# A change to a kernel

A Trainium2 kernel in raw Bass for eight cores. Each change is traced through the code before it is run; then its result is given, and at the end why.

## The inputs

From the reference program:

~~~python
kernel_name = 'mk_recurrent_d2_jaxref_r8_0f5d6e'
~~~

The reference program's inputs, by name, type and shape, before any split over the cores:

~~~text
L0_attn_x: float32 [2, 1024, 128]
L0_attn_w_qkv: float32 [384, 128]
L0_attn_w_out: float32 [128, 128]
L0_attn_b_out: float32 [128]
L0_ffn_gamma1: float32 [128]
L0_ffn_Wq: float32 [128, 128]
L0_ffn_bq: float32 [128]
L0_ffn_Wdown: float32 [128, 64]
L0_ffn_bdown: float32 [64]
L0_ffn_Wup: float32 [64, 256]
L0_ffn_bup: float32 [256]
L0_ffn_Wo: float32 [128, 128]
L0_ffn_bo: float32 [128]
L0_ffn_gamma2: float32 [128]
L0_ffn_Wg: float32 [128, 8]
L0_ffn_bg: float32 [8]
L0_ffn_We: float32 [8, 128, 128]
L1_attn_Wq: float32 [128, 128]
L1_attn_Aq: float32 [128, 8]
L1_attn_Bq: float32 [8, 128]
L1_attn_Wk: float32 [128, 128]
L1_attn_Ak: float32 [128, 8]
L1_attn_Bk: float32 [8, 128]
L1_attn_Wv: float32 [128, 128]
L1_attn_Av: float32 [128, 8]
L1_attn_Bv: float32 [8, 128]
L1_attn_Wp: float32 [128, 128]
L1_ffn_ln1_g: float32 [128]
L1_ffn_ln1_b: float32 [128]
L1_ffn_w1: float32 [512, 128]
L1_ffn_b1: float32 [512]
L1_ffn_ln2_g: float32 [512]
L1_ffn_ln2_b: float32 [512]
L1_ffn_w2: float32 [128, 512]
L1_ffn_b2: float32 [128]
~~~

## The kernel

This version passes the check below. Parts that the changes do not touch are left out, as marked.

~~~python
import concourse.bass as bass
from concourse import mybir
from contextlib import ExitStack
F32 = mybir.dt.float32
BF16 = mybir.dt.bfloat16
ALU = mybir.AluOpType
ACT = mybir.ActivationFunctionType
AX = mybir.AxisListType
NCORES = 8
B, N, D, H = 2, 1024, 128, 16
HD = D // H
P = 128
NT = N // P
PIECES = 2
QT = PIECES
TP = NT // PIECES
W = TP * P
SHARE = NCORES // B
L = 64
E = 8
HID = 512
HC = HID // P
R = 8
QUAD = 4
NQ = H // QUAD
OUT = HD + 1
BANK = 512
LIN = BANK // (D + H)
PARTS = 3
BLOCK = PARTS * HD
ROW_ALIBI = PARTS * BLOCK
ROW_MAX = ROW_ALIBI + PARTS
ROWS = ROW_MAX + 2 * PARTS
# ... lines 34 to 40 stand in the diff
LN_EPS = 1e-5
RMS_EPS = 1e-6
LOWEST = -3.0e38
ROUND = 1.5 * 2 ** 23
A_IDENT, A_LIN, A_WQ, A_MASK, A_PICK = 0, P, P + 3 * D, P + 4 * D, P + 4 * D + H
A_V = A_PICK + QUAD * OUT
V_G1, V_G2, V_BO, V_LN1G, V_LN1B, V_LN2G, V_LN2B = 0, 1, 2, 3, 4, 5, 5 + HC
V_COLS = 5 + 2 * HC
# ... lines 49 to 53 left out
M_IDENT, M_KQ, M_QK = 0, P, P + MASKED
M_COLS = M_QK + W
BIAS_ROWS = 32 * (PARTS - 1) + 1
def need(eng, sem, n):
    if n > 0:
        eng.wait_ge(sem, n)
def mixer_kernel(nc, a, out):
    with ExitStack() as c:
        def sb(name, shape, dt=F32):
            return c.enter_context(nc.sbuf_tensor(name, shape, dt))
# ... lines 64 to 73 left out
        cols = w_a[:, A_V:A_V + V_COLS]
# ... lines 75 to 84 left out
        pick = w_a[:, A_PICK:A_PICK + QUAD * OUT]
        masks = sb("masks", [P, M_COLS], BF16)
        ident_bf = masks[:, M_IDENT:M_IDENT + P]
        mask_kq = masks[:, M_KQ:M_KQ + MASKED]
        mask_qk = masks[:, M_QK:M_QK + W]
# ... lines 90 to 116 left out
        prod = sb("prod", [P, 2, 2, H * H * HD])
# ... lines 118 to 136 left out
        y_sb = sb("y_sb", [P, QT, D])
        gy = sb("gy", [P, QT, D])
        sgy = sb("sgy", [P, QT, D])
# ... lines 140 to 142 left out
        vr1 = sb("vr1", [P, QT])
        rln1 = sb("rln1", [P, QT])
        parts_q = sb("parts_q", [P, PARTS, QT * P], BF16)
        parts_k = sb("parts_k", [P, PIECES, PARTS, W], BF16)
        b_qkv = sb("b_qkv", [P, 3 * D + E])
        qa = sb("qa", [ROWS, QT, H, P], BF16)
        ka = sb("ka", [ROWS, PIECES, H, W], BF16)
        vg = sb("vg", [P, NT, H, 32])
        m = sb("m", [P, len(PASSES), H])
        mpart = sb("mpart", [P, 2, PARTS, OCT], BF16)
        mrest = sb("mrest", [P, 2, 2, OCT])
# ... lines 154 to 160 stand in the diff
        o_sb = sb("o_sb", [P, QT, D])
        asum = sb("asum", [P, 2])
        mean = sb("mean", [P, 2])
        inv = sb("inv", [P, 2])
# ... lines 165 to 167 left out
        be2_rep = sb("be2_rep", [P, HC, P])
        hst6 = sb("hst6", [P, QT, 6])
        hmv = sb("hmv", [P, QT, 2])
        hve = sb("hve", [P, QT])
# ... lines 172 to 179 stand in the diff
        p_B = psum("p_B", 1)
        p_F = psum("p_F", 1)
        p_C = psum("p_C", 1)
        p_M = psum("p_M", 2)
        p_X = psum("p_X", 1)
        p_S = psum("p_S", 2)
        t_o, t_x2, c_x2, c_g = (
            p_F[:, 0:P], p_F[:, P:2 * P], p_F[:, 2 * P:3 * P], p_F[:, 3 * P + 1:3 * P + 1 + E])
# ... lines 188 to 194 stand in the diff
        m_bank = (p_M[:, 0:BANK], p_M[:, BANK:2 * BANK])
        x_in = [sem(f"x_in{i}") for i in range(2)]
        wa_in, bq_in, lin_in, wb_in, wc_in, ops_in = sem("wa_in"), sem("bq_in"), sem("lin_in"), sem("wb_in"), sem("wc_in"), sem("ops_in")
# ... lines 198 to 207 left out
        projB, qkv_ok, p1_ok, s1_ok, mx_ok, sub_ok, exp_ok, sum_ok, rs_ok, p2_ok, or_ok, on_ok = (sem(n) for n in (
            "projB", "qkv_ok", "p1_ok", "s1_ok", "mx_ok", "sub_ok", "exp_ok", "sum_ok", "rs_ok", "p2_ok", "or_ok", "on_ok"))
# ... lines 210 to 218 left out
        stored_q = [sem(f"stored_q{i}") for i in range(QT)]
        stored_k = [sem(f"stored_k{i}") for i in range(PIECES)]
        rows_q = [sem(f"rows_q{i}") for i in range(QT)]
        rows_k = [[sem(f"rows_k{i}_{g}") for g in range(NQ)] for i in range(PIECES)]
# ... lines 223 to 226 left out
        m_in = [sem(f"m_in{i}") for i in range(UNITS // OCT)]
        e_ps, e_ok, pv_ps, o_evac, out_ps, rd_ok, o_norm = (sem(n) for n in (
            "e_ps", "e_ok", "pv_ps", "o_evac", "out_ps", "rd_ok", "o_norm"))
        mall_ok, fac_d, fac_ok, both_ok = sem("mall_ok"), sem("fac_d"), sem("fac_ok"), sem("both_ok")
# ... lines 231 to 233 left out
        EARLY, LATE, L1W, OPS = 3, 2, 3, 4 + TP
        STEPS = NT + 6
        GROUPS = [(0, 2), (2, NT)]
        T_GROUPS = [(0, 2), (2, TP), (TP, NT)]
        LIN_GROUPS = [(t, min(t + LIN, NT)) for t in range(0, NT, LIN)]
# ... lines 239 to 245 stand in the diff
        def stats_group(t):
            return 0 if t < GROUPS[0][1] else 1
        def t_group(t):
            return [t < hi for _, hi in T_GROUPS].index(True)
        def rows_at(t):
            return slice(t * P, (t + 1) * P)
        Q0, K0, Q1, K1 = range(2 * PIECES)
        def split_parts(n):
            return parts_q[:, :, rows_at(n // 2)] if n in (Q0, Q1) else parts_k[:, n // 2]
        def split_width(n):
            return P if n in (Q0, Q1) else W
        def split_bank(n):
            return (p_B if n == K1 else s_bank[1])[:, 0:split_width(n)]
        BANK_ORDER = []
        for u in range(UNITS):
            BANK_ORDER.append(("unit", u))
            if u > 0 and u % OCT == 0:
                BANK_ORDER.append(("maxima", u // OCT - 1))
        BANK_ORDER.append(("maxima", UNITS // OCT - 1))
        def unit_bank(u):
            return s_bank[BANK_ORDER.index(("unit", u)) % 2]
        def maxima_bank(oct_):
            return s_bank[BANK_ORDER.index(("maxima", oct_)) % 2][0:PARTS * OCT, 0:P // 2].bitcast(BF16)
        def wait_bank(eng, kind, i):
            k = BANK_ORDER.index((kind, i))
            if k >= 2:
                before, j = BANK_ORDER[k - 2]
                if before == "unit":
# ... lines 274 to 282 stand in the diff
            first = GROUPS[0][1]
            sp.dma_start(x_sb[:, 0:first, :], x_d[:, 0:first, :]).then_inc(x_in[0], 16)
            sp.dma_start(down[:], a["down"]).then_inc(wa_in, 16)
            sp.dma_start(x_sb[:, first:NT, :], x_d[:, first:NT, :]).then_inc(x_in[1], 16)
# ... lines 287 to 294 left out
            sp.dma_start(ident_bf, masks_d[:, 0:P]).then_inc(ops_in, 16)
            for k in range(TP):
                sp.dma_start(mask_kq[:, AT[k]:AT[k] + WIDTH[k]],
                             masks_d[:, P + k * P + FIRST_Q[k]:P + (k + 1) * P]).then_inc(ops_in, 16)
            sp.dma_start(mask_qk, masks_d[:, P + W:P + 2 * W]).then_inc(ops_in, 16)
            sp.dma_start(ka[ROW_ALIBI:ROWS], a["k_rows"].bitcast(BF16)).then_inc(ops_in, 16)
            sp.dma_start(qa[ROW_ALIBI:ROW_MAX].rearrange("r q h t -> r (q h t)"),
                         a["q_rows"].bitcast(BF16).rearrange("r h n -> r (h n)")).then_inc(ops_in, 16)
            def store_query(qt, part):
                sp.wait_ge((part1, part2, part3)[part], 2 * qt + 1)
                for copy in range(PARTS):
                    sp.dma_start(split_q[qt, part, copy], parts_q[:, part, rows_at(qt)]).then_inc(stored_q[qt], 16)
            def load_query(qt):
                sp.wait_ge(stored_q[qt], 16 * PARTS * PARTS)
                sp.dma_start(qa[0:ROW_ALIBI, qt].rearrange("r h t -> r (h t)"),
                             split_q[qt].rearrange("a c (d h) t -> (a c d) (h t)", d=HD)).then_inc(rows_q[qt], 16)
            def store_key(piece, part):
                sp.wait_ge((part1, part2, part3)[part], 2 * piece + 2)
                sp.dma_start(split_k[piece, part], parts_k[:, piece, part]).then_inc(stored_k[piece], 16)
            def load_key(piece, g):
                sp.wait_ge(stored_k[piece], 16 * PARTS)
                heads = slice(g * QUAD, (g + 1) * QUAD)
                src = split_k[piece].rearrange("a (d h) t -> (a d) h t", d=HD)[:, heads].rearrange("r h t -> r (h t)")
                for block in range(PARTS):
# ... lines 319 to 326 stand in the diff
                                 mrows[part * OCT:(part + 1) * OCT, oct_ % 2, :]).then_inc(m_in[oct_], 16)
            def store_output(qt):
                sp.wait_ge(y1_ok, qt + 1)
                sp.dma_start(out_t[:, qt, :], sgy[:, qt, :]).then_inc(out_done, 16)
            def all_stored():
                sp.wait_ge(out_done, 16 * QT)
            out_t = out.rearrange("(k p) d -> p k d", p=P)
            for part in range(PARTS):
                store_query(0, part)
            load_query(0)
            for part in range(PARTS):
                store_key(0, part)
            for g in range(NQ):
                load_key(0, g)
            for part in range(PARTS):
# ... lines 342 to 344 left out
            for part in range(PARTS):
                store_key(1, part)
            for g in range(NQ):
# ... lines 348 to 354 left out
        def _(v):
# ... lines 356 to 361 left out
            def statistics(group):
# ... lines 363 to 370 left out
                nc.vector.tensor_scalar(ve[:, lo:hi], mv[:, lo:hi, 1], LN_EPS, None, ALU.add).then_inc(ve_ok, 1)
                if group > 0:
                    nc.vector.tensor_scalar(nm[:, lo:hi], mv[:, lo:hi, 0], -1.0, None, ALU.mult).then_inc(nm_ok, 1)
# ... lines 374 to 421 left out
            def output_bias_parts():
# ... lines 423 to 425 left out
                for part in range(PARTS):
                    row = b_parts[32 * part:32 * part + 1]
# ... lines 428 to 432 left out
            def linear_quotients(group):
# ... lines 434 to 444 left out
                for j in range(n):
                    last = nc.vector.tensor_tensor(lin[:, b, j * D:(j + 1) * D].rearrange("p (h m) -> p h m", m=HD),
# ... lines 447 to 542 left out
            def ternary_weights():
# ... lines 544 to 546 left out
                for n in range(2):
                    nc.vector.tensor_scalar(w[n], w[n], inv[:, n:n + 1], ROUND, ALU.mult, ALU.add).then_inc(w1_v, 1)
# ... lines 549 to 551 left out
                for n in range(2):
                    nc.vector.tensor_scalar(w[n], w[n], 1.0, mean[:, n:n + 1], ALU.min, ALU.mult).then_inc(w1_v, 1)
            def ffn_bias(part):
                at, wide = (0, HID) if part == 0 else (HID, D)
                v.wait_ge(w1_ps, 3 + part)
                nc.vector.tensor_tensor(b_ffn[:, at:at + wide], p_X[:, 0:wide], b_ffn[:, at:at + wide], ALU.add).then_inc(w1_v, 1)
            def split_rest(n):
                v.wait_ge(part1, n + 1)
                nc.vector.tensor_tensor(split_bank(n), split_bank(n), split_parts(n)[:, 0], ALU.subtract).then_inc(rest_ok, 1)
            def split_last(n):
                parts = split_parts(n)
                v.wait_ge(part2, n + 1)
                nc.vector.tensor_tensor(parts[:, 2], split_bank(n), parts[:, 1], ALU.subtract).then_inc(part3, 1)
            def second_norm_factor():
                v.wait_ge(ve1_ok, TP + 1)
                nc.vector.reciprocal(vr1[:], ve1[:].rearrange("p (q t) -> p q t", t=TP)[:, :, 0]).then_inc(vr1_ok, 1)
                v.wait_ge(vr1_ok, 1)
                nc.vector.tensor_tensor(vr1[:], vr1[:], mv1[:].rearrange("p (q t) c -> p q t c", t=TP)[:, :, 0, 1], ALU.mult).then_inc(vr1_ok, 1)
                v.wait_ge(vr1_ok, 2)
                nc.vector.tensor_scalar(vr1[:], vr1[:], LN_EPS, None, ALU.add).then_inc(vr1_ok, 1)
            def hidden(qt):
                v.wait_ge(r_ln1, 1)
                v.wait_ge(ph_ok, qt + 1)
                v.wait_ge(w1_v, 11)
                v.wait_ge(so_ps, len(LIN_GROUPS))
                nc.vector.scalar_tensor_tensor(h[:, qt, :], p_X[:], rln1[:, qt:qt + 1],
                                               b_ffn[:, 0:HID], ALU.mult, ALU.add).then_inc(h_ok, 1)
            def hidden_statistics(qt):
                v.wait_ge(gelu_ok, qt + 1)
                nc.vector.bn_stats(hst6[:, qt, :], h[:, qt, :]).then_inc(hst, 1)
                v.wait_ge(hst, 3 * qt + 1)
                nc.vector.bn_aggr(hmv[:, qt, :], hst6[:, qt, :]).then_inc(hst, 1)
                v.wait_ge(hst, 3 * qt + 2)
                nc.vector.tensor_scalar(hve[:, qt:qt + 1], hmv[:, qt, 1:2], LN_EPS, None, ALU.add).then_inc(hst, 1)
            def keep_y():
                v.wait_ge(y_ps, 1)
                nc.vector.tensor_tensor(y_sb[:], p_X[:, 0:QT * D].rearrange("p (s d) -> p s d", d=D),
                                        b_ffn[:, HID:HID + D].unsqueeze(1).broadcast_to([P, QT, D]),
                                        ALU.add).then_inc(y_ok, 1)
            def silu_y():
# ... lines 592 to 602 stand in the diff
            def piece_factors():
                v.wait_ge(s_max, UNITS)
                nc.vector.tensor_tensor(m_all[:], m[:, 1, :], m[:, 2, :], ALU.max).then_inc(mall_ok, 1)
                v.wait_ge(mall_ok, 1)
# ... lines 607 to 631 stand in the diff
                v.wait_ge(gy_ok, 1)
                nc.vector.scalar_tensor_tensor(sgy[:, qt, :], p_B[:, 2 * P:3 * P], 0.5, gy[:, qt, :],
                                               ALU.mult, ALU.mult).then_inc(sgy_ok, 1)
                v.wait_ge(sgy_ok, qt + 1)
                nc.vector.tensor_tensor(sgy[:, qt, :], sgy[:, qt, :], x_sb[:, qt * TP, :], ALU.add).then_inc(y1_ok, 1)
# ... lines 637 to 652 left out
            for n in range(1, STEPS):
# ... lines 654 to 707 left out
                if n == 8:
                    split_rest(Q0)
# ... lines 710 to 714 left out
                    linear_quotients(1)
                if live(n - 5):
                    shift1(n - 5)
# ... lines 718 to 750 stand in the diff
        @block.tensor
        def _(pe):
            def fold_weights():
# ... lines 754 to 757 left out
                nc.tensor.matmul(p_F[:, 0:2 * D], b_down_rep[:], down[:, D:3 * D], start=True, stop=True).then_inc(prep_ps, 1)
            def transposes(group):
                need(pe, xT_ok, group)
# ... lines 761 to 767 left out
            def linear_projections(chunk):
                pe.wait_ge(xT_ok, chunk + 2)
                pe.wait_ge(lin_in, 16)
                need(pe, ql_ok, 2 * chunk)
                need(pe, vl_ok, chunk)
                nc.tensor.matmul(m_bank[0], w_a[:, A_LIN:A_LIN + D], xT[:, chunk * W:(chunk + 1) * W], start=True, stop=True).then_inc(lq_ps, 1)
                for j in range(TP):
                    last = nc.tensor.matmul(p_S[:, j * 2 * D:(j + 1) * 2 * D], xT[:, rows_at(chunk * TP + j)],
                                            w_a[:, A_LIN + D:A_LIN + 3 * D], start=True, stop=True)
                last.then_inc(lkv_ps, 1)
            def key_values(chunk):
                pe.wait_ge(ql_ok, 2 * chunk + 2)
                pe.wait_ge(vl_ok, chunk + 1)
                for t in range(chunk * TP, (chunk + 1) * TP):
                    last = nc.tensor.matmul(m_bank[1][:, 0:D + 1], kl[:, t, :], vl[:, t, :],
                                            start=(t == 0), stop=(t == NT - 1))
                if chunk == PIECES - 1:
                    last.then_inc(kv_ps, 1)
            def linear_numerators(group):
# ... lines 787 to 789 left out
                for t in range(lo, hi):
                    last = nc.tensor.matmul(s_bank[group % 2][:, (t - lo) * (D + H):(t - lo + 1) * (D + H)],
                                            ql_T[:, rows_at(t)], bdks[:], start=True, stop=True)
                last.then_inc(nd_ps, 1)
            def linear_transposes(group):
                lo, hi = LIN_GROUPS[group]
                pe.wait_ge(lin_ok, group + 1)
                for j in range(hi - lo):
                    last = nc.tensor.transpose(s_bank[group % 2][:, j * P:(j + 1) * P],
                                               lin[:, group % 2, j * D:(j + 1) * D], ident)
                last.then_inc(lin_T_ps, 1)
            def linear_output(group):
# ... lines 802 to 807 left out
                for j in range(hi - lo):
                    last = nc.tensor.matmul(s_bank[group % 2][:, j * D:(j + 1) * D], lin[:, group % 2, j * P:(j + 1) * P],
# ... lines 810 to 817 left out
            def layer1_weights():
# ... lines 819 to 824 left out
                for n in range(3):
                    last = nc.tensor.matmul(p_F[:, n * D:(n + 1) * D], lora[:, 0, n * D:(n + 1) * D],
# ... lines 827 to 843 left out
            def experts(t):
# ... lines 845 to 848 left out
                for k in range(2):
                    last = nc.tensor.matmul(m_bank[k], x2_T[:, t % 2, :],
# ... lines 851 to 855 left out
            def sum_scores(t, part):
# ... lines 857 to 859 left out
                for d in range(part * HD // 2, (part + 1) * HD // 2):
                    last = nc.tensor.matmul(c_sc.rearrange("p (h g) -> p h g", g=H), ident, products[:, d],
# ... lines 862 to 874 left out
            def project_queries(qt):
# ... lines 876 to 878 left out
                pe.wait_ge(x1T_ok, TP * qt + 1)
                nc.tensor.matmul(split_bank(2 * qt), w_c[:, C_QKV:C_QKV + D], x1T[:, rows_at(TP * qt)], start=True, stop=True).then_inc(kq_ps, 1)
            def project_keys(piece):
                pe.wait_ge(part3, 2 * piece + 1)
                need(pe, on_ok, NT if piece == 1 else 0)
                pe.wait_ge(x1T_ok, TP * (piece + 1))
                nc.tensor.matmul(split_bank(2 * piece + 1), w_c[:, C_QKV + D:C_QKV + 2 * D], x1T[:, piece * W:(piece + 1) * W],
                                 start=True, stop=True).then_inc(kq_ps, 1)
            def ffn_bias(part):
# ... lines 888 to 892 left out
                for k in range(HC):
                    last = nc.tensor.matmul(p_X[:, 0:D], be2_rep[:, k, :], w_c[:, C_W2 + k * D:C_W2 + (k + 1) * D],
                                            start=(k == 0), stop=(k == HC - 1))
                last.then_inc(w1_ps, 1)
            def hidden(qt):
                pe.wait_ge(w1_s, 5)
                pe.wait_ge(w1_v, 11)
                pe.wait_ge(vg_ok, NT)
                need(pe, h_ok, qt)
                nc.tensor.matmul(p_X[:], x1T[:, rows_at(TP * qt)], w1g[:], start=True, stop=True).then_inc(ph_ok, 1)
            def transpose_hidden(qt):
                pe.wait_ge(h_ok, QT)
                need(pe, hT_ok, qt)
                pe.wait_ge(hn_ok, qt + 1)
                for k in range(HC):
                    last = nc.tensor.transpose(p_X[:, k * P:(k + 1) * P], h[:, qt, k * P:(k + 1) * P], ident)
                last.then_inc(hn_T, 1)
            def second():
                pe.wait_ge(hT_ok, QT)
                for qt in range(QT):
                    for k in range(HC):
                        last = nc.tensor.matmul(p_X[:, qt * D:(qt + 1) * D], hT[:, qt, k * P:(k + 1) * P], w2g[:, k, :],
# ... lines 915 to 921 stand in the diff
                pe.wait_ge(ops_in, 16 * OPS)
                pe.wait_ge(so_ok, len(LIN_GROUPS))
                pe.wait_ge(part3, Q1 + 1)
                wait_bank(pe, "unit", u)
                nc.tensor.matmul(unit_bank(u), qa[0:ROW_MAX, qt, head], ka[0:ROW_MAX, piece, head, :],
                                 start=True, stop=True).then_inc(s_ps, 1)
            def transpose_maxima(oct_):
                pe.wait_ge(ops_in, 16 * OPS)
# ... lines 930 to 981 stand in the diff
                need(pe, of_ok, qt)
                nc.tensor.transpose(p_B[:, P:2 * P], o_sb[:, qt, :], ident).then_inc(of_ps, 1)
            def last_projection(qt):
                pe.wait_ge(of_ok, qt + 1)
                need(pe, sgy_ok, qt)
                nc.tensor.matmul(p_B[:, 2 * P:3 * P], of_T[:, qt, :], w_c[:, C_WP:C_WP + D], start=True, stop=True).then_inc(sp_ps, 1)
            def scores(lo, hi):
                for u in range(lo, hi):
                    unit_scores(u)
                    if u > 0 and u % OCT == 0:
                        transpose_maxima(u // OCT - 1)
# ... lines 993 to 1001 left out
            for n in range(1, STEPS):
# ... lines 1003 to 1056 left out
                    linear_numerators(1)
                if n == 4:
                    linear_transposes(0)
                if live(n - 3):
# ... lines 1061 to 1085 stand in the diff
            last_projection(1)
        @block.scalar
        def _(s):
            s.dma_start(w_a[:, A_WQ:A_COLS], a["w_a"][:, A_WQ:A_COLS]).then_inc(wa_in, 16)
# ... lines 1090 to 1100 left out
            def copy_xT(group):
                lo, hi = T_GROUPS[group]
                s.wait_ge(xs_T, hi)
                nc.scalar.copy(xT[:, lo * P:hi * P], p_X[:, 0:(hi - lo) * P]).then_inc(xT_ok, 1)
            def linear_exps(chunk):
# ... lines 1106 to 1108 left out
                nc.scalar.activation(mn[:, 0, :], m_bank[0], ACT.Relu, scale=-1.0).then_inc(mn_ok, 1)
# ... lines 1110 to 1112 left out
                nc.scalar.copy(vl[:, chunk * TP:(chunk + 1) * TP, 0:D], k_ps[:, :, 1, :]).then_inc(vl_ok, 1)
                s.wait_ge(mn_ok, 2 * chunk + 1)
                nc.scalar.activation(mn[:, 0, :], mn[:, 0, :], ACT.Exp, scale=-1.0).then_inc(ex_ok, 1)
                s.wait_ge(mn_ok, 2 * chunk + 2)
                nc.scalar.activation(mn[:, 1, :], mn[:, 1, :], ACT.Exp, scale=-1.0).then_inc(ex_ok, 1)
            def copy_linT(group):
                lo, hi = LIN_GROUPS[group]
                s.wait_ge(lin_T_ps, group + 1)
                nc.scalar.copy(lin[:, group % 2, 0:(hi - lo) * P], s_bank[group % 2][:, 0:(hi - lo) * P]).then_inc(linT_ok, 1)
# ... lines 1122 to 1126 left out
            def softmax_exp(t):
                s.wait_ge(sub_ok, t + 1)
                nc.scalar.activation(att[:, t % 2, :], att[:, t % 2, :], ACT.Exp).then_inc(exp_ok, 1)
# ... lines 1130 to 1143 left out
            def ffn_gains():
                nc.scalar.activation(w1g[:], w_c[:, C_W1:C_W1 + HID], ACT.Copy, scale=cols[:, V_LN1G:V_LN1G + 1]).then_inc(w1_s, 1)
                for k in range(HC):
                    last = nc.scalar.activation(w2g[:, k, :], w_c[:, C_W2 + k * D:C_W2 + (k + 1) * D], ACT.Copy,
# ... lines 1148 to 1157 left out
            def square_x2(t):
                s.wait_ge(x2_back, t + 1)
                s.wait_ge(set_ok, 6)
                nc.scalar.activation(sq[:], p_F[:, 2 * P:3 * P + 1], ACT.Square, accum_out=ss[:, t:t + 1]).then_inc(ss_ok, 1)
            def keep_x2(t):
                s.wait_ge(x2_back, t + 1)
                need(s, acc_ok, t - 1)
                nc.scalar.copy(em[:, t % 2, :, E], c_x2).then_inc(x2_ok, 1)
# ... lines 1166 to 1170 left out
            def weigh_experts(t):
# ... lines 1172 to 1174 left out
                for e in range(E):
                    last = nc.scalar.activation(em[:, t % 2, :, e], p_M[:, e * D:(e + 1) * D], ACT.Copy,
                                                scale=wg[:, t % 2, e:e + 1])
                last.then_inc(em_ok, 1)
# ... lines 1179 to 1182 left out
            def copy_x1T(t):
                s.wait_ge(xs1_T, t + 1)
                nc.scalar.copy(x1T[:, rows_at(t)], t_v).then_inc(x1T_ok, 1)
            def copy_values(t):
                s.wait_ge(v_ps, t + 1)
                s.wait_ge(set_vg, 2)
                nc.scalar.copy(vg[:, t, :, 0:HD], c_v.rearrange("p (h d) -> p h d", d=HD)).then_inc(vg_ok, 1)
            def first_part(n):
                s.wait_ge(kq_ps, n + 1)
                nc.scalar.copy(split_parts(n)[:, 0], split_bank(n)).then_inc(part1, 1)
            def second_part(n):
                s.wait_ge(rest_ok, n + 1)
                nc.scalar.copy(split_parts(n)[:, 1], split_bank(n)).then_inc(part2, 1)
            def copy_maxima(oct_):
                s.wait_ge(mT_ps, oct_ + 1)
                if oct_ >= 2:
                    s.wait_ge(m_in[oct_ - 2], 16 * PARTS)
                nc.scalar.copy(mrows[:, oct_ % 2, :], maxima_bank(oct_)).then_inc(mrow_ok, 1)
            def gelu(qt):
                s.wait_ge(h_ok, qt + 1)
                nc.scalar.activation(h[:, qt, :], h[:, qt, :], ACT.Gelu).then_inc(gelu_ok, 1)
            def copy_hT(qt):
                s.wait_ge(hn_T, qt + 1)
                nc.scalar.copy(hT[:, qt, :], p_X[:]).then_inc(hT_ok, 1)
# ... lines 1207 to 1222 stand in the diff
            def copy_of_T(qt):
                s.wait_ge(of_ps, qt + 1)
                nc.scalar.copy(of_T[:, qt, :], p_B[:, P:2 * P]).then_inc(of_ok, 1)
            for group, (lo, hi) in enumerate(T_GROUPS):
# ... lines 1227 to 1283 left out
                    copy_linT(2)
                if n == 6:
                    copy_linT(1)
# ... lines 1287 to 1311 stand in the diff
            nc.gpsimd.memset(vg[:], 0.0).then_inc(set_vg, 1)
            g.wait_ge(set_vg, 1)
            nc.gpsimd.memset(vg[:, :, :, HD:HD + 1], 1.0).then_inc(set_vg, 1)
            g.wait_ge(set_ok, 1)
            def inverse_deviation(group):
# ... lines 1317 to 1323 left out
                nc.gpsimd.tensor_tensor(nmr[:, lo:hi], nm[:, lo:hi], rstd[:, lo:hi], ALU.mult).then_inc(nmr_ok, 1)
# ... lines 1325 to 1328 left out
            def products_qk(t):
                g.wait_ge(qkv_ok, t + 1)
                need(g, s1_ok, t - 1)
                q = qkv[:, t % QKV_BUFS, 0:D].rearrange("p (h d) -> p h d", d=HD)
                k = qkv[:, t % QKV_BUFS, D:2 * D].rearrange("p (d g) -> p d g", d=HD)
                dst = prod[:, t % 2, 0, :].rearrange("p (h d g) -> p h d g", h=H, d=HD)
                for lo in (0, HD // 2):
                    d = slice(lo, lo + HD // 2)
                    nc.gpsimd.tensor_tensor(dst[:, :, d, :], q[:, :, d].unsqueeze(3).broadcast_to([P, H, HD // 2, H]),
                                            k[:, d, :].unsqueeze(1).broadcast_to([P, H, HD // 2, H]), ALU.mult).then_inc(p1_ok, 1)
            def products_av(t, part):
                g.wait_ge(exp_ok, t + 1)
                need(g, or_ok, 2 * (t - 1))
# ... lines 1342 to 1344 left out
                nc.gpsimd.tensor_tensor(prod[:, t % 2, 1, part * HALF:(part + 1) * HALF].rearrange("p (h d g) -> p h d g", g=H, d=HD),
                                        w.unsqueeze(2).broadcast_to([P, half_h, HD, H]),
                                        val.unsqueeze(1).broadcast_to([P, half_h, HD, H]), ALU.mult).then_inc(p2_ok, 1)
# ... lines 1348 to 1353 left out
            def root_second_norm():
                g.wait_ge(vr1_ok, 3)
                nc.gpsimd.tensor_tensor(rln1[:], vr1[:], half[:, 0:QT], ALU.pow).then_inc(r_ln1, 1)
            def root_hidden(qt):
# ... lines 1358 to 1364 stand in the diff
                nc.gpsimd.tensor_scalar(rest[:, 0], m[:, n, lo:lo + OCT], -1.0, None, ALU.mult).then_inc(mrest_ok, 1)
                g.wait_ge(mrest_ok, 4 * oct_ + 1)
                nc.gpsimd.tensor_copy(mp[:, 0], rest[:, 0]).then_inc(mrest_ok, 1)
                g.wait_ge(mrest_ok, 4 * oct_ + 2)
                nc.gpsimd.tensor_tensor(rest[:, 1], rest[:, 0], mp[:, 0], ALU.subtract).then_inc(mrest_ok, 1)
                g.wait_ge(mrest_ok, 4 * oct_ + 3)
                nc.gpsimd.tensor_copy(mp[:, 1], rest[:, 1]).then_inc(mrest_ok, 1)
                g.wait_ge(mrest_ok, 4 * oct_ + 4)
                nc.gpsimd.tensor_tensor(mp[:, 2], rest[:, 1], mp[:, 1], ALU.subtract).then_inc(mp_ok, 1)
            def normalise_hidden(qt):
                g.wait_ge(r_h, qt + 1)
                nc.gpsimd.tensor_scalar(h[:, qt, :], h[:, qt, :], hmv[:, qt, 0:1], hrstd[:, qt:qt + 1],
                                        ALU.subtract, ALU.mult).then_inc(hn_ok, 1)
# ... lines 1378 to 1389 left out
                    products_qk(n)
                if live(n - 3):
                    root_square(n - 3)
# ... lines 1393 to 1403 stand in the diff
    own = np.arange(N) % SHARE == core % SHARE
    pieces = [np.arange(N) // W == i for i in range(PIECES)]
    return np.concatenate([np.concatenate([np.flatnonzero(own & p), np.flatnonzero(~own & p)]) for p in pieces])
def constants(core):
# ... lines 1408 to 1419 left out
    for _ in range(PARTS):
        alibi.append(bf16(bias))
        bias = bias - value(alibi[-1])
    alibi = np.stack(alibi).reshape(PARTS, H, PIECES, W).transpose(0, 2, 1, 3)
    own_piece = np.eye(PIECES)[:, None, :, None, None]
    ones = bf16(np.broadcast_to(own_piece, (PIECES, PARTS, PIECES, H, W)).reshape(PIECES * PARTS, PIECES, H, W))
    hidden = np.where(keys[0:W][:, None] > by_tile[0][None, :], -1e30, 0.0)
# ... lines 1427 to 1432 left out
def shared(x):
# ... lines 1434 to 1437 left out
    head = np.arange(P) // HD
    mask = (head[:, None] == np.arange(H)[None, :]).astype(np.float32)
    pick = np.eye(P, dtype=np.float32).reshape(P, QUAD, 32)[:, :, 0:OUT].reshape(P, QUAD * OUT)
# ... lines 1441 to 1482 left out
~~~

## The check

Each version is built for the chip and then run in the instruction-level simulator with its race detector on. The run must end, and the outputs must be finite and agree with the reference within bounds. A version can fail by a data race, a semaphore race, a deadlock, NaN or inf, wrong values, a read of memory that it has not written, or a refusal by the build. The simulator fills memory that was never written with NaN and refuses most reads of bytes that still belong to an earlier tile.

## Change 1, to the kernel above

~~~diff
--- before.py
+++ after.py
@@ -34,7 +34,10 @@
 PASSES = [(0, 0, True), (1, 0, False), (1, 1, True)]
 UNITS = len(PASSES) * H
 OCT = 8
-FIRST_Q = [0] + [(j * P * SHARE // (SHARE - 1)) // SHARE // 2 * 2 for j in range(TP - 1)]
+OCTS = [(0, 0), (1, 0), (0, 8), (1, 8), (2, 0), (2, 8)]
+ITEMS = 2 * H + H
+QUADS = 2 * (H // 4)
+FIRST_Q = [0, 0] + [(P * SHARE // (SHARE - 1)) // SHARE // 2 * 2] * (TP - 2)
 WIDTH = [P - q for q in FIRST_Q]
 AT = [sum(WIDTH[:k]) for k in range(TP)]
 MASKED = sum(WIDTH)
@@ -154,7 +157,7 @@
         mrows = sb("mrows", [PARTS * OCT, 2, P], BF16)
         m_all = sb("m_all", [P, H])
         fac = sb("fac", [P, 2, H])
-        oT = sb("oT", [P, 2, P])
+        oT = sb("oT", [P, 2, QT * P])
         rd = sb("rd", [P, H])
         o_first = sb("o_first", [P, H, OUT])
         o_both = sb("o_both", [P, H, OUT])
@@ -172,8 +175,7 @@
         hrstd = sb("hrstd", [P, QT])
         thy = th
         of_T = sb("of_T", [P, QT, P])
-        pr = prod[:, 0].rearrange("p b n -> p (b n)").rearrange("p (s n) -> p s n", s=2 * QUAD)
-        masked = prod[:, 1, 0].rearrange("p (s n) -> p s n", n=W)
+        pr = prod[:].rearrange("p a b n -> p (a b n)").rearrange("p (s n) -> p s n", s=2 * QUAD)
         lin = mn
         h = mn
         hT = kl[:].rearrange("p k d -> p (k d)").rearrange("p (s n) -> p s n", s=QT)
@@ -188,7 +190,7 @@
         c_eps = p_F[:, 3 * P:3 * P + 1]
         c_sc = p_C[:, 0:H * H]
         c_acc = p_X[:, 2 * P:3 * P]
-        c_out = p_C[:, 0:H * OUT]
+        c_out = p_C[:, 0:len(PASSES) * H * OUT].rearrange("p (n c) -> p n c", n=len(PASSES))
         o_ps = p_B[:, 3 * D:4 * D]
         t_v, c_v = p_X[:, 0:P], p_X[:, P:2 * P]
         s_bank = (p_S[:, 0:BANK], p_S[:, BANK:2 * BANK])
@@ -239,7 +241,11 @@
         HALF = H * H * HD // 2
         AHEAD = {(11, 2): (0, 2), (12, 0): (2, 4), (12, 1): (4, 6), (12, 2): (6, 8), (13, 0): (8, 10), (13, 1): (10, 12), (13, 2): (12, 14)}
         FIRST_U = 14
-        FFN = 2
+        E_LAG = 8
+        VALUES_AT = {(2 * QUAD * q + 9 if q < NQ else 2 * H + QUAD * (q - NQ) + 5): q for q in range(QUADS)}
+        EVAC_AT = {e + 1: q for e, q in VALUES_AT.items()}
+        PICK_AT = {e + 3: q for e, q in VALUES_AT.items()}
+        END = max(PICK_AT) + 1
         block = c.enter_context(nc.Block())
         def live(t):
             return 0 <= t < NT
@@ -274,9 +280,19 @@
                     eng.wait_ge(s_max, j + 1)
                 else:
                     eng.wait_ge(mrow_ok, j + 1)
-        SPREAD = UNITS - H + QUAD
-        def e_bank(u):
-            return m_bank[u % 2] if u < SPREAD else (m_bank + s_bank)[u % 4]
+        def unit(u):
+            n, lo = OCTS[u // OCT]
+            return n, lo + u % OCT
+        SPREAD = ITEMS - 2 * QUAD
+        def e_bank(e):
+            return m_bank[e % 2] if e < SPREAD else (m_bank + s_bank)[e % 4]
+        def item_quad(e):
+            return e // (2 * QUAD) if e < 2 * H else (e - 2 * H) // QUAD + NQ
+        def item_slot(e):
+            return (e // 2 if e < 2 * H else e - 2 * H) % (2 * QUAD)
+        def item_view(tile, e):
+            cut = FIRST_Q[2 * (e % 2)]
+            return tile[:, 0:BANK].rearrange("p (k n) -> p k n", k=2)[:, :, cut:]
         @block.sync
         def _(sp):
             x_d = a["x"].rearrange("(k p) d -> p k d", p=P)
@@ -319,8 +335,9 @@
                     dst = ka[block * BLOCK:(block + 1) * BLOCK, piece, heads].rearrange("r h t -> r (h t)")
                     sp.dma_start(dst, src).then_inc(rows_k[piece][g], 16)
             def maxima_rows(oct_):
-                qt, piece, _ = PASSES[oct_ * OCT // H]
-                lo, row = oct_ * OCT % H, ROW_MAX + piece * PARTS
+                n, lo = OCTS[oct_]
+                qt, piece, _ = PASSES[n]
+                row = ROW_MAX + piece * PARTS
                 for part in range(PARTS):
                     sp.wait_ge(mrow_ok, oct_ + 1)
                     sp.dma_start(qa[row + part:row + part + 1, qt, lo:lo + OCT],
@@ -592,11 +609,11 @@
                 v.wait_ge(thy_ok, 1)
                 nc.vector.scalar_tensor_tensor(gy[:], thy[:], 1.0, y_sb[:], ALU.add, ALU.mult).then_inc(gy_ok, 1)
             def maximum(u):
-                n, dst = u // H, m[:, u // H, u % H:u % H + 1]
+                n, head = unit(u)
+                dst = m[:, n, head:head + 1]
                 v.wait_ge(s_ps, u + 1)
                 if PASSES[n][2]:
-                    v.wait_ge(s1_ok, NT)
-                    nc.vector.tensor_tensor_reduce(masked[:, u % 2, :], unit_bank(u), mask_qk, 1.0, LOWEST, ALU.add, ALU.max,
+                    nc.vector.tensor_tensor_reduce(unit_bank(u), unit_bank(u), mask_qk, 1.0, LOWEST, ALU.add, ALU.max,
                                                    dst).then_inc(s_max, 1)
                 else:
                     nc.vector.tensor_reduce(dst, unit_bank(u), AX.X, ALU.max).then_inc(s_max, 1)
@@ -607,25 +624,28 @@
                 nc.vector.tensor_tensor(fac[:], m[:, 1:3, :], m_all[:].unsqueeze(1).broadcast_to([P, 2, H]),
                                         ALU.subtract).then_inc(fac_d, 1)
             def divide(qt):
-                ot = c_out.rearrange("p (j r) -> p j r", r=OUT) if qt == 0 else o_both
+                ot = c_out[:, 0].rearrange("p (j r) -> p j r", r=OUT) if qt == 0 else o_both
                 if qt == 0:
                     v.wait_ge(out_ps, NQ)
                 else:
-                    v.wait_ge(both_ok, 3)
+                    v.wait_ge(both_ok, 4)
                 nc.vector.reciprocal(rd[:], ot[:, :, HD]).then_inc(rd_ok, 1)
                 v.wait_ge(rd_ok, qt + 1)
                 nc.vector.tensor_tensor(o_sb[:, qt, :].rearrange("p (j d) -> p j d", d=HD), ot[:, :, 0:HD],
                                         rd[:].unsqueeze(2).broadcast_to([P, H, HD]), ALU.mult).then_inc(o_norm, 1)
             def outputs(n):
-                ot = c_out.rearrange("p (j r) -> p j r", r=OUT)
-                v.wait_ge(out_ps, NQ * (n + 1))
+                ot = c_out[:, n].rearrange("p (j r) -> p j r", r=OUT)
+                v.wait_ge(out_ps, NQ * n)
+                f = [fac[:, k, :].unsqueeze(2).broadcast_to([P, H, OUT]) for k in range(2)]
+                if n == 1:
+                    nc.vector.tensor_copy(o_first[:], ot).then_inc(both_ok, 1)
+                    v.wait_ge(both_ok, 1)
+                    v.wait_ge(fac_ok, 1)
+                    nc.vector.tensor_tensor(o_first[:], o_first[:], f[0], ALU.mult).then_inc(both_ok, 1)
+                    return
                 v.wait_ge(fac_ok, 1)
-                f = fac[:, n - 1, :].unsqueeze(2).broadcast_to([P, H, OUT])
-                if n == 1:
-                    nc.vector.tensor_tensor(o_first[:], ot, f, ALU.mult).then_inc(both_ok, 1)
-                    return
-                nc.vector.tensor_tensor(o_both[:], ot, f, ALU.mult).then_inc(both_ok, 1)
-                v.wait_ge(both_ok, 2)
+                nc.vector.tensor_tensor(o_both[:], ot, f[1], ALU.mult).then_inc(both_ok, 1)
+                v.wait_ge(both_ok, 3)
                 nc.vector.tensor_tensor(o_both[:], o_both[:], o_first[:], ALU.add).then_inc(both_ok, 1)
             def last_x(qt):
                 v.wait_ge(sp_ps, qt + 1)
@@ -718,33 +738,30 @@
                 if n == 10:
                     second_norm_factor()
                 ahead(n, 2)
-            for e in range(UNITS + 12):
-                if e == 1:
-                    split_rest(K1)
-                if e == 3:
-                    split_last(K1)
-                if e == FFN + 2:
-                    hidden(0)
-                if e == FFN + 4:
-                    hidden(1)
-                if e == FFN + 7:
-                    hidden_statistics(0)
-                    hidden_statistics(1)
-                if e == FFN + 16:
-                    keep_y()
-                if e == FFN + 20:
-                    silu_y()
-                u = FIRST_U + e
+            for e in range(-E_LAG, END):
+                u = FIRST_U + E_LAG + e
                 if u < UNITS:
                     maxima(u, u + 1)
                 if u == UNITS:
                     piece_factors()
-                if e == 23:
+                if e == -E_LAG + 3:
+                    split_rest(K1)
+                if e == -E_LAG + 5:
+                    split_last(K1)
+                if e in (-E_LAG + 6, -E_LAG + 7):
+                    hidden(e + E_LAG - 6)
+                if e == 4:
+                    hidden_statistics(0)
+                    hidden_statistics(1)
+                if e == 14:
+                    keep_y()
+                if e == 18:
+                    silu_y()
+                if e == 2 * H + 6:
                     divide(0)
-                if e == 34:
+                    outputs(1)
+                if e == 2 * H + 12:
                     last_x(0)
-                if e == 42:
-                    outputs(1)
             outputs(2)
             divide(1)
             last_x(1)
@@ -915,7 +932,7 @@
                                                 start=(k == 0), stop=(k == HC - 1))
                 last.then_inc(y_ps, 1)
             def unit_scores(u):
-                n, head = u // H, u % H
+                n, head = unit(u)
                 qt, piece, causal = PASSES[n]
                 pe.wait_ge(rows_q[qt], 16)
                 pe.wait_ge(rows_k[piece][head // QUAD], 16 * PARTS)
@@ -930,52 +947,68 @@
                 pe.wait_ge(mp_ok, oct_ + 1)
                 wait_bank(pe, "maxima", oct_)
                 nc.tensor.transpose(maxima_bank(oct_), mpart[:, oct_ % 2].rearrange("p r j -> p (r j)"), ident_bf).then_inc(mT_ps, 1)
-            def unit_exponents(u):
-                n, head = u // H, u % H
-                qt, piece, causal = PASSES[n]
+            def item_exponents(e):
+                joint = e < 2 * H
+                head, piece = (e // 2, 0) if joint else (e - 2 * H, 1)
                 rows = ROW_MAX + PARTS * (1 + piece)
-                pe.wait_ge(m_in[u // OCT], 16 * PARTS)
-                if u < 2:
+                for oct_ in ([2 * (head // OCT), 2 * (head // OCT) + 1] if joint else [2 * QT + head // OCT]):
+                    pe.wait_ge(m_in[oct_], 16 * PARTS)
+                if e < 2:
                     pe.wait_ge(em_ok, NT)
-                elif u < SPREAD + 2:
-                    pe.wait_ge(e_ok, u - 1)
-                elif u < SPREAD + 4:
+                elif e < SPREAD + 2:
+                    pe.wait_ge(e_ok, e - 1)
+                elif e < SPREAD + 4:
                     pe.wait_ge(s_max, UNITS)
                     pe.wait_ge(mrow_ok, UNITS // OCT)
                 else:
-                    pe.wait_ge(e_ok, u - 3)
-                if causal:
-                    nc.tensor.matmul(e_bank(u)[:, 0:MASKED], ident_bf, mask_kq, start=True, stop=False)
+                    pe.wait_ge(e_ok, e - 3)
+                bank = e_bank(e)
+                if joint:
+                    chunks = (2 * (e % 2), 2 * (e % 2) + 1)
+                    cut = FIRST_Q[chunks[0]]
+                    for i, k in enumerate(chunks):
+                        nc.tensor.matmul(bank[:, i * QT * P:(i + 1) * QT * P].rearrange("p (q t) -> p q t", q=QT),
+                                         ka[0:rows, 0, head, k * P:(k + 1) * P], qa[0:rows, :, head, :],
+                                         start=i == 0, stop=False)
+                    cols = mask_kq[:, AT[chunks[0]]:AT[chunks[0]] + 2 * WIDTH[chunks[0]]].rearrange("p (k n) -> p k n", k=2)
+                    nc.tensor.matmul(bank.rearrange("p (k n) -> p k n", k=2)[:, :, cut:P], ident_bf, cols,
+                                     start=False, stop=True).then_inc(e_ps, 1)
+                    return
+                nc.tensor.matmul(bank[:, 0:MASKED], ident_bf, mask_kq, start=True, stop=False)
                 for k in range(TP):
-                    at, wide, first = (AT[k], WIDTH[k], FIRST_Q[k]) if causal else (k * P, P, 0)
-                    last = nc.tensor.matmul(e_bank(u)[:, at:at + wide], ka[0:rows, piece, head, k * P:(k + 1) * P],
-                                            qa[0:rows, qt, head, first:],
-                                            start=not causal, stop=not causal or k == TP - 1)
+                    last = nc.tensor.matmul(bank[:, AT[k]:AT[k] + WIDTH[k]], ka[0:rows, 1, head, k * P:(k + 1) * P],
+                                            qa[0:rows, 1, head, FIRST_Q[k]:], start=False, stop=k == TP - 1)
                 last.then_inc(e_ps, 1)
             def values(q):
-                n, g = q // NQ, q % NQ
-                qt, piece, causal = PASSES[n]
-                pe.wait_ge(e_ok, QUAD * (q + 1))
+                joint = q < NQ
+                piece, g = (0, q) if joint else (1, q - NQ)
+                pe.wait_ge(e_ok, 2 * QUAD * (q + 1) if joint else 2 * H + QUAD * (g + 1))
                 pe.wait_ge(vg_ok, NT if piece == 1 else TP)
                 pe.wait_ge(lg_ok, NT)
                 pe.wait_ge(x2_ok, NT)
                 need(pe, o_evac, q)
                 for k in range(TP):
-                    at, wide, first = (AT[k], WIDTH[k], FIRST_Q[k]) if causal else (k * P, P, 0)
+                    first = FIRST_Q[k]
                     for j in range(QUAD):
                         head = QUAD * g + j
-                        slot = (H * n + head) % (2 * QUAD)
-                        last = nc.tensor.matmul(p_F[32 * j:32 * (j + 1), first:P], vg[:, TP * piece + k, head, :],
-                                                pr[:, slot, at:at + wide], start=(k == 0), stop=(k == TP - 1))
+                        if joint:
+                            at, end = k * QT * P + first, QT * P
+                        else:
+                            at, end = AT[k], P
+                        last = nc.tensor.matmul(p_F[32 * j:32 * (j + 1), first:end], vg[:, TP * piece + k, head, :],
+                                                pr[:, head % (2 * QUAD), at:at + end - first], start=(k == 0), stop=(k == TP - 1))
                 last.then_inc(pv_ps, 1)
             def pick_outputs(q):
-                n, g = q // NQ, q % NQ
+                cols = slice(q % NQ * QUAD * OUT, (q % NQ + 1) * QUAD * OUT)
                 pe.wait_ge(o_evac, q + 1)
                 pe.wait_ge(sub_ok, NT)
-                need(pe, o_norm, 1 if n == 1 else 0)
-                need(pe, both_ok, 1 if n == 2 else 0)
-                nc.tensor.matmul(c_out[:, g * QUAD * OUT:(g + 1) * QUAD * OUT], oT[:, q % 2, :], pick,
-                                 start=True, stop=True).then_inc(out_ps, 1)
+                if q < NQ:
+                    nc.tensor.matmul(c_out[:, 0, cols], oT[:, q % 2, 0:P], pick, start=True, stop=True)
+                    nc.tensor.matmul(c_out[:, 1, cols], oT[:, q % 2, P:2 * P], pick, start=True, stop=True).then_inc(out_ps, 1)
+                    return
+                pe.wait_ge(o_norm, 1)
+                pe.wait_ge(both_ok, 1)
+                nc.tensor.matmul(c_out[:, 2, cols], oT[:, q % 2, 0:P], pick, start=True, stop=True).then_inc(out_ps, 1)
             def last_transpose(qt):
                 pe.wait_ge(o_norm, qt + 1)
                 pe.wait_ge(part3, K1 + 1)
@@ -1061,25 +1094,25 @@
                     back(n - 3)
                 ahead(n, 2)
             project_keys(1)
-            for e in range(UNITS + 12):
-                if e < UNITS:
-                    unit_exponents(e)
-                if e >= 5 and (e - 5) % QUAD == 0 and (e - 5) // QUAD < UNITS // QUAD:
-                    values((e - 5) // QUAD)
-                if e >= 9 and (e - 9) % QUAD == 0 and (e - 9) // QUAD < UNITS // QUAD:
-                    pick_outputs((e - 9) // QUAD)
-                u = FIRST_U + e
+            for e in range(-E_LAG, END):
+                if 0 <= e < ITEMS:
+                    item_exponents(e)
+                if e in VALUES_AT:
+                    values(VALUES_AT[e])
+                if e in PICK_AT:
+                    pick_outputs(PICK_AT[e])
+                u = FIRST_U + E_LAG + e
                 if u < UNITS:
                     scores(u, u + 1)
                 if u == UNITS:
                     transpose_maxima(UNITS // OCT - 1)
-                if e in (FFN, FFN + 2):
-                    hidden((e - FFN) // 2)
-                if e in (FFN + 11, FFN + 13):
-                    transpose_hidden((e - FFN - 11) // 2)
-                if e == FFN + 15:
+                if e in (-E_LAG + 5, -E_LAG + 6):
+                    hidden(e + E_LAG - 5)
+                if e in (8, 10):
+                    transpose_hidden((e - 8) // 2)
+                if e == 12:
                     second()
-                if e == 30:
+                if e == 2 * H + 9:
                     last_transpose(0)
                     last_projection(0)
             last_transpose(1)
@@ -1207,16 +1240,21 @@
             def y_tanh():
                 s.wait_ge(y_ok, 1)
                 nc.scalar.activation(thy[:], y_sb[:], ACT.Tanh, scale=0.5).then_inc(thy_ok, 1)
-            def exponential(u):
-                wide = MASKED if PASSES[u // H][2] else W
-                s.wait_ge(e_ps, u + 1)
-                s.wait_ge(or_ok, 2 * (NT - 1))
-                need(s, pv_ps, u // QUAD - 1)
-                nc.scalar.activation(pr[:, u % (2 * QUAD), 0:wide], e_bank(u)[:, 0:wide], ACT.Exp).then_inc(e_ok, 1)
+            def exponential(e):
+                s.wait_ge(e_ps, e + 1)
+                s.wait_ge(or_ok, 2 * (NT - 1) if item_slot(e) < QUAD else 2 * NT)
+                need(s, pv_ps, item_quad(e) - 1)
+                slot = pr[:, item_slot(e)]
+                if e < 2 * H:
+                    half_slot = slot[:, e % 2 * BANK:(e % 2 + 1) * BANK]
+                    nc.scalar.activation(item_view(half_slot, e), item_view(e_bank(e), e), ACT.Exp).then_inc(e_ok, 1)
+                    return
+                nc.scalar.activation(slot[:, 0:MASKED], e_bank(e)[:, 0:MASKED], ACT.Exp).then_inc(e_ok, 1)
             def evacuate(q):
+                wide = QT * P if q < NQ else P
                 s.wait_ge(pv_ps, q + 1)
                 need(s, out_ps, q - 1)
-                nc.scalar.copy(oT[:, q % 2, :], p_F[:, 0:P]).then_inc(o_evac, 1)
+                nc.scalar.copy(oT[:, q % 2, 0:wide], p_F[:, 0:wide]).then_inc(o_evac, 1)
             def piece_factors():
                 s.wait_ge(fac_d, 1)
                 nc.scalar.activation(fac[:], fac[:], ACT.Exp).then_inc(fac_ok, 1)
@@ -1287,25 +1325,25 @@
             ffn_gains()
             first_part(K1)
             second_part(K1)
-            for e in range(UNITS + 12):
-                if e == FFN + 5:
+            for e in range(-E_LAG, END):
+                if e == -1:
                     gelu(0)
                     gelu(1)
-                u = FIRST_U + e
+                u = FIRST_U + E_LAG + e
                 if u <= UNITS and u % OCT == 0:
                     copy_maxima(u // OCT - 1)
-                if e < UNITS:
+                if 0 <= e < ITEMS:
                     exponential(e)
-                if e >= 6 and (e - 6) % QUAD == 0 and (e - 6) // QUAD < UNITS // QUAD:
-                    evacuate((e - 6) // QUAD)
-                if e in (FFN + 12, FFN + 14):
-                    copy_hT((e - FFN - 12) // 2)
-                if e == FFN + 17:
+                if e in EVAC_AT:
+                    evacuate(EVAC_AT[e])
+                if e in (9, 11):
+                    copy_hT((e - 9) // 2)
+                if e == 15:
                     y_tanh()
-                if e == 30:
+                if e == 2 * H + 8:
+                    piece_factors()
+                if e == 2 * H + 9:
                     copy_of_T(0)
-                if e == 40:
-                    piece_factors()
             copy_of_T(1)
         @block.gpsimd
         def _(g):
@@ -1358,7 +1396,7 @@
                 g.wait_ge(hst, 3 * qt + 3)
                 nc.gpsimd.tensor_tensor(hrstd[:, qt:qt + 1], hve[:, qt:qt + 1], half[:, 0:1], ALU.pow).then_inc(r_h, 1)
             def minus_maxima(oct_):
-                n, lo = oct_ * OCT // H, oct_ * OCT % H
+                n, lo = OCTS[oct_]
                 mp, rest = mpart[:, oct_ % 2], mrest[:, oct_ % 2]
                 g.wait_ge(s_max, OCT * (oct_ + 1))
                 need(g, mT_ps, oct_ - 1)
@@ -1393,11 +1431,12 @@
             root_second_norm()
             minus_maxima(0)
             minus_maxima(1)
+            minus_maxima(2)
             root_hidden(0)
             root_hidden(1)
             normalise_hidden(0)
             normalise_hidden(1)
-            for oct_ in range(2, UNITS // OCT):
+            for oct_ in range(3, UNITS // OCT):
                 minus_maxima(oct_)
 def token_order(core):
     import numpy as np
~~~

### Trace

1. The hunks, in order.
 - Constants: `OCTS`, `ITEMS` = 48, `QUADS` = 8, new `FIRST_Q`.
 - `oT` doubles. `pr` covers all of `prod`. `masked` goes.
 - `c_out` grows to three passes in `p_C`.
 - `VALUES_AT`, `EVAC_AT`, `PICK_AT`, `END`, `E_LAG` replace `FFN`.
 - `unit`, `item_quad`, `item_slot`, `item_view` are added, and `e_bank` changes.
 - `maxima_rows`, `minus_maxima` and `unit_scores` follow `OCTS`.
 - `maximum` writes into its own PSUM bank and loses its `s1_ok` wait.
 - `divide` and `outputs` recount `both_ok`.
 - PE: joint `item_exponents`, `values`, `pick_outputs`.
 - ScalarE: `exponential`, `evacuate`.
 - The late loops start at e = -8. GpSimd moves `minus_maxima(2)` forward.

2. Shapes. P*SHARE//3 = 170, 170//4 = 42, so `FIRST_Q` = [0,0,42,42], `WIDTH` = [128,128,86,86], `AT` = [0,128,256,342], `MASKED` = 428. The mask DMAs cut by the same lists. Chunk 3 formerly began at 84; it now includes columns 42..83, whose mask comes from the full table in `masks_d`. No visible query is dropped. `masks` grows 84 bytes and `oT` 1024 bytes per partition, which is small.

3. Does the joint bank accumulate correctly? i=0 has `start=i == 0` and writes columns 0:256. i=1 writes 256:512 without start. The Trainium skill's PSUM page says the first matmul clears the whole 2 KiB bank's bits, and a later one overwrites where a bit is clear, so the second half overwrites stale data. The mask then adds to `[:, :, cut:P]`, columns cut..127 of each 256, which are tile 0's queries. `cols` is 2*128 from 0, or 2*86 from 256. The shapes agree as [128,2,86], and 512 fp32 fill exactly one bank.

4. Who writes the rows read? Joint items read `qa[0:78]` for both tiles of one head. Heads 0-7 wait `m_in[0]` and `m_in[1]`, which are (0,0) and (1,0) in `OCTS`; heads 8-15 wait 2 and 3. Piece 1 waits `m_in[4 + head//8]`, and its piece-0 rows of tile 1 were already waited for by earlier items. `minus_maxima` waits s_max >= 8*(oct+1), and `unit` fills the octs in that order. This closes.

5. Slots. `pr` has 8 slots of 1024 fp32. Chunk k of a head lies at 256k, as `half_slot` writes it and `at = k*QT*P+first` reads it. Slots 0-3 are `prod[:,0]`, last used by t=6, under or_ok >= 14. Slots 4-7 are `prod[:,1]`, t=7, under 2*NT = 16. Does that also cover t=7's score products? Its AV products wait `exp_ok`, which follows the score sums, so yes. Reuse: e=16 (quad 2) waits pv_ps >= 1; e=32 (quad 4) waits 3; e=44 (quad 7) waits 6. Each is the quad that last held the slots.

6. Banks for items. e<40 alternates `m_bank`; e=2 waits e_ok >= 1, e=39 waits 38. e=42 and 43 take `s_bank` after s_max 48 and mrow_ok 6. e=44 waits e_ok 41, so item 40 is read; e=47 waits 44, so item 43 is read. No conflict.

7. `values` now writes `p_F` columns 0:256, over `t_x2`. It waits `lg_ok` and `x2_ok` at NT, and logits come after x2's transpose. The exact copy lines are left out. Chunk k=0 has first=0, so start covers all columns in each quadrant. The four quadrants have separate bits. `evacuate` reads 0:256 only for q<4, and the next `values` waits `o_evac`.

8. `c_out`: 3*16*9 = 432 columns, one bank. Picks 0-3 write passes 0 and 1, one `out_ps` each. `divide(0)` and the copy in `outputs(1)` wait 4. Picks 4-7 wait o_norm >= 1 and both_ok >= 1, so both bank readers have finished before PE writes again. `c_sc` is done by sub_ok >= NT. Counts: copy 1, multiply 2, multiply 3, add 4; `divide(1)` waits 4. `outputs(2)` waits out_ps 8 and then both_ok 3, which includes the `o_first` product.

9. In-place `maximum`: one PSUM input, one SBUF mask, fp32 output to PSUM, which the PSUM page allows. The next writer of that bank waits `s_max`. The removed `s1_ok` wait guarded only the old `masked` scratch.

10. Does the early loop deadlock? ScalarE issues `second_part(K1)` before its loop, and it waits for VectorE's `split_rest(K1)`, now at e=-5 after maximum(17). Unit 17's bank follows unit 16 (`s_max` 17). Unit 18 is the first to need mrow_ok 2, from `copy_maxima(1)` in ScalarE's loop. maximum(17) needs no such copy; M1's transpose needs only mp_ok 2 from s_max 16. So the order resolves, by one unit.

11. Units 8-13 now use tile 1 and wait `rows_q[1]`. Every unit already waits part3 >= 3, so Q1 is split; the SP lines around its load are left out, though the printed `store_query`/`load_query` need nothing later than Q1's parts.

12. FFN: PE hidden(0) at e=-3, VectorE at -2, PE hidden(1) at -2, VectorE at -1, gelu at -1, statistics at 4, GpSimd after `minus_maxima(2)` (s_max 24, VectorE e=1). Transpose 2 at e=2 needs mp_ok 3, which does not wait for the FFN beyond `hidden`. Transpose 3 at e=10 needs normalised hidden, reached from statistics at e=4. `transpose_hidden` at 8 and 10, copies at 9 and 11, `second` at 12, `keep_y` at 14, tanh at 15, silu at 18: each follows its producer.

13. The tail. `VALUES_AT` keys are 9,17,25,33,37,41,45,49; the last pick is at 52, END = 53. Factors are requested at VectorE e=26. At e=38 VectorE divides, copies and then waits `fac_ok`, given by ScalarE at e=40 after exponential(40), which needs pv_ps 5 from PE e=37. PE pick 4 at e=40 needs the copy and `o_norm`, not `fac`. PE e=41 transposes, ScalarE e=41 copies, VectorE e=44 runs `last_x(0)`. `last_transpose(1)` waits o_norm 2, after `last_x(0)`. No cycle.

14. Weighing: the riskiest new access is the unstarted second half of the joint bank, closed by the bank-wide clear of the first matmul. The tightest order is `split_rest(K1)` at unit 17, closed by unit 18 being the first to need the copy. What remains is only in lines left out (the SP order, the SBUF total). The forecast is that the version passes.

Verdict before the run: it passes the check (chance of passing: 80 in 100).

### Result

The version passed the check.

## Why change 1 passed

A near version read memory that it had not written, or went out of bounds:

~~~text
RuntimeError: Attempt to read data for sbuf tensor m (id: 79) accessed memory that's uninitialized
~~~

From that version to this one:

~~~diff
--- before.py
+++ after.py
@@ -1397,5 +1397,5 @@
                 nc.gpsimd.tensor_tensor(hrstd[:, qt:qt + 1], hve[:, qt:qt + 1], half[:, 0:1], ALU.pow).then_inc(r_h, 1)
             def minus_maxima(oct_):
-                n, lo = oct_ * OCT // H, oct_ * OCT % H
+                n, lo = OCTS[oct_]
                 mp, rest = mpart[:, oct_ % 2], mrest[:, oct_ % 2]
                 g.wait_ge(s_max, OCT * (oct_ + 1))
@@ -1432,9 +1432,10 @@
             minus_maxima(0)
             minus_maxima(1)
+            minus_maxima(2)
             root_hidden(0)
             root_hidden(1)
             normalise_hidden(0)
             normalise_hidden(1)
-            for oct_ in range(2, UNITS // OCT):
+            for oct_ in range(3, UNITS // OCT):
                 minus_maxima(oct_)
 def token_order(core):
~~~

The version holds because `minus_maxima` takes its pass and head offset from `n, lo = OCTS[oct_]`, the same table that `unit` uses when `maximum` writes `m`. With octet 1, units 8 to 15 fill pass 1, heads 0 to 7, and `OCTS[1]` = (1, 0) reads exactly those columns after `s_max` 16.

The near version kept `oct_ * OCT // H, oct_ * OCT % H`. For octet 1 that gives pass 0, offset 8, so `m[:, 0, 8:16]` is read although only units 16 to 23 write it. The wait on `s_max` 16 does not cover them. The message names `m` as uninitialised; of the octets only octet 1 can make that read, since octet 0 gives (0, 0) under both formulas, octet 2 gives (1, 0), which units 8 to 15 wrote, and octets 3 to 5 agree. The rule comes from the message and the code: a count does not cover columns that only instructions after the counted ones write.

The other differing hunk, not run on its own, breaks a cycle that the near version has. With `minus_maxima(2)` after `normalise_hidden(1)`, the PE stops at `transpose_maxima(2)` (e = 2) for `mp_ok` 3. VectorE stops at `maximum(25)` (e = 3), before `hidden_statistics` (e = 4), whose `hst` count Pool's `root_hidden(0)` needs. Issuing `minus_maxima(2)` first needs only `s_max` 24 and `mT_ps` 1, neither of which waits for `hidden_statistics`.

The trace in hindsight. Step 4 decided it: `minus_maxima` waits for 8*(oct+1) maxima and `unit` fills the octets in the `OCTS` order, so the indices read and the indices written agree. Step 12 closed the second risk with "Transpose 2 at e=2 needs mp_ok 3, which does not wait for the FFN beyond `hidden`", which recounts correctly.



Step 7 rested on left-out copy lines for `t_x2`, and step 11 on left-out SP lines around the load of `qa` for tile 1. The SBUF total could not be formed. The pass settles all three for the simulator and the build; it settles nothing about a chip.

To carry over. When the order of units changes, check that every consumer that waits on a running count maps that count to the same indices as the producer. Also check that its place in its own queue does not put it behind work which depends on its result.
